# A change to a kernel

A Trainium2 kernel in raw Bass. Each change is traced through the code before it is run; then its result is given, and at the end why.

## The inputs

From the reference program:

~~~python
kernel_name = 'mk_gnn_preln_d1_gnn_r32_8086b9'
_drawn_inputs = setup_inputs
def setup_inputs(seed: int=0):
    np.random.seed(seed)
    _w = jnp.asarray
    def _rec_inputs():
        import jax
        import jax.numpy as jnp
        _gk = jax.random.key(seed)
        x = -0.000202 + 1 * jax.random.normal(jax.random.fold_in(_gk, 1), (50000, 128), jnp.float32)
        src = jax.random.randint(jax.random.fold_in(_gk, 2), (50000,), 0, 50000, jnp.int32)
        dst = jax.random.randint(jax.random.fold_in(_gk, 3), (50000,), 0, 50000, jnp.int32)
        _o = jnp.argsort(dst, stable=True)
        src = src[_o]
        dst = dst[_o]
        edge_attr_64 = 0.000155561 + 1.00019 * jax.random.normal(jax.random.fold_in(_gk, 11), (50000, 64), jnp.float32)
        return (x, src, dst, edge_attr_64)
    x, src, dst, edge_attr_64 = _rec_inputs()
    def _L0_gnn_setup():
        import jax, jax.numpy as jnp
        import numpy as np
        N_NODES, N_EDGES = (50000, 18750)
        NODE_DIM, EDGE_DIM = (128, 64)
        H, HD = (4, 32)
        key = jax.random.key(seed)
        k = jax.random.split(key, 6)
        node_features = jax.random.normal(k[0], (N_NODES, NODE_DIM), jnp.float32)
        edge_indices = jax.random.randint(k[1], (2, N_EDGES), 0, N_NODES, jnp.int32)
        edge_features = jax.random.normal(k[2], (N_EDGES, EDGE_DIM), jnp.float32)
        W_node = jax.random.normal(k[3], (H * HD, NODE_DIM), jnp.float32) / np.sqrt(NODE_DIM).astype(np.float32)
        W_edge = jax.random.normal(k[4], (H * HD, EDGE_DIM), jnp.float32) / np.sqrt(EDGE_DIM).astype(np.float32)
        a = jax.random.normal(k[5], (H, 3 * HD), jnp.float32)
        return {'node_features': node_features, 'edge_indices': edge_indices, 'edge_features': edge_features, 'W_node': W_node, 'W_edge': W_edge, 'a': a}
    _L0_gnn_all = _L0_gnn_setup()
    _L0_gnn_in = {k: v for k, v in _L0_gnn_all.items() if k in ('W_node', 'W_edge', 'a')}
    del _L0_gnn_all
    return {'x': x, 'src': src, 'dst': dst, 'edge_attr_64': edge_attr_64, 'L0_gnn_W_node': _L0_gnn_in['W_node'], 'L0_gnn_W_edge': _L0_gnn_in['W_edge'], 'L0_gnn_a': _L0_gnn_in['a']}
def setup_inputs(seed=0):
    import zlib
    import numpy as np
    out = dict(_drawn_inputs(seed))
    spreads = {}
    factors = {}
    for name, (base, spread) in spreads.items():
        noise = np.random.default_rng([zlib.crc32(name.encode()), seed]).standard_normal(out[name].shape)
        drawn = base * np.exp(spread * noise) if base else spread * noise
        out[name] = jnp.asarray(drawn.astype(out[name].dtype))
    for name, factor in factors.items():
        out[name] = (out[name] * factor).astype(out[name].dtype)
    return out
~~~

## The kernel

This version passes the check below. Parts that the changes do not touch are left out, as marked.

~~~python
import itertools
import concourse.bass as bass
from concourse import mybir
from contextlib import ExitStack
LOOP = 15
class Step:
    def __init__(self, turn, at):
        self.turn, self.at = turn, at
    def __add__(self, n):
        return Step(self.turn, self.at + n)
    def value(self, scale=1, plus=0):
        const = scale * self.at + plus
        return const if self.turn is None else self.turn * (LOOP * scale) + const
    def turns(self, ring, scale=1, plus=0):
        const = scale * (self.at // ring) + plus
        return const if self.turn is None else self.turn * (LOOP // ring * scale) + const
def gat_layer(nc, x, src, dst, edge, w_node, w_edge, att, out):
    f32, i32, bf16 = mybir.dt.float32, mybir.dt.int32, mybir.dt.bfloat16
    ALU, ACT, AX = mybir.AluOpType, mybir.ActivationFunctionType, mybir.AxisListType
    N, D = x.shape
    E, K = edge.shape
    H = att.shape[0]
    HD = D // H
    EPS = 1e-5
    NEWTON = 3
    P = 128
    NT = 100
    UNITS = N // NT
    GU = 4
    STEPS = UNITS // GU
    GB = 5
    BU = GU * GB
    BATCHES = STEPS // GB
    UH = BU * H
    LONG = 3 * GB
    BR = LONG // GB
    SHORT = 3
    TURNED, MULTIPLIED, WEIGHED, SUMMED = 1, 2, 2 * GB + 1, 2 * GB + 2
    HC = D + H
    UC, UP = 4, UNITS // 4
    BL = 125
    NB = E // BL
    BP, BC = 100, NB // 100
    assert UNITS * NT == N and STEPS * GU == UNITS and BATCHES * GB == STEPS and NB * BL == E
    assert UC * UP == UNITS and BP * BC == NB and 2 * K == P and D == P and N == E
    start_scratch = nc.dram_tensor("window_start_scratch", (UNITS,), i32, kind="Internal").ap()
    flag_scratch = nc.dram_tensor("same_as_before_scratch", (UNITS, H, P + 1), f32, kind="Internal").ap()
    rel_scratch = nc.dram_tensor("relative_node_scratch", (UNITS * P,), bf16, kind="Internal").ap()
    ctx = ExitStack()
    with ctx:
        def sb(name, shape, dt=f32):
            return ctx.enter_context(nc.sbuf_tensor(name, shape, dt))
        def pb(name, shape, dt=f32):
            return ctx.enter_context(nc.psum_tensor(name, shape, dt))
        def sem(name):
            return ctx.enter_context(nc.semaphore(name))
        ident = sb("ident", [P, P])
        node_iota = sb("node_iota", [P, NT])
        unit_node0 = sb("unit_node0", [UP, UC])
        ones = sb("ones", [P, P])
# ... lines 61 to 66 left out
        w_h = sb("w_h", [D, HC])
        w_tgt = sb("w_tgt", [D, H])
        w_edge2 = sb("w_edge2", [P, 2, H])
# ... lines 70 to 72 left out
        block = sb("block", [UP, UC])
# ... lines 74 to 81 left out
        dst_rel = sb("dst_rel", [UP, UC, P])
# ... lines 83 to 90 left out
        hs = sb("hs", [P, BR, BU, HC])
        o = sb("o", [NT, GB, GU, D])
        mask = sb("mask", [P, BR, BU, NT])
        rel_row = sb("rel_row", [NT, GB, GU, P], bf16)
        maskT = sb("maskT", [NT, BR, BU, P], bf16)
        moments = sb("moments", [P, BR, BU, 2, 2, 3])
        wcol = sb("wcol", [P, BR, BU, H])
        rstd = sb("rstd", [P, BR, BU, 2])
        flags = sb("flags", [UH, BR, P + 1])
        ef = sb("ef", [P, GB, GU, K])
        efT = sb("efT", [P, SHORT, 2, P])
        negmean2 = sb("negmean2", [P, SHORT, GU, 2])
        rs = sb("rs", [P, SHORT, GU, D])
        rn = sb("rn", [NT, SHORT, GU, D])
        rsT = sb("rsT", [D, SHORT, GU, P])
        rnT = sb("rnT", [D, SHORT, GU, NT])
# ... lines 107 to 115 left out
        z_a = sb("z_a", [P, BU, H])
        z_b = sb("z_b", [P, BU, H])
# ... lines 118 to 122 left out
        diff = sb("diff", [UH, P])
        ex = sb("ex", [UH, P])
        em = sb("em", [UH, P])
        cfwd = sb("cfwd", [UH, P])
        sfwd = sb("sfwd", [UH, P])
        rest = sb("rest", [UH, P])
        den = sb("den", [UH, P])
# ... lines 130 to 132 left out
        wrow = sb("wrow", [UH, P])
        p_src = pb("p_src", [P, GU, P])
        p_node = pb("p_node", [P, 512])
        p_z = pb("p_z", [P, 512])
        p_misc = pb("p_misc", [P, 512])
# ... lines 138 to 172 left out
        idx_ready, var4_ready, guess_ready, rstd_steps = sem("idx_ready"), sem("var4_ready"), sem("guess_ready"), sem("rstd_steps")
        tgt_steps, tgt3_ready, z3_done = sem("tgt_steps"), sem("tgt3_ready"), sem("z3_done")
        z_steps, z_ready, z_T, flag_steps = sem("z_steps"), sem("z_ready"), sem("z_T"), sem("flag_steps")
        max_steps, mseg_ready, diff_ready = sem("max_steps"), sem("mseg_ready"), sem("diff_ready")
        em_ready, ex_ready = sem("em_ready"), sem("ex_ready")
        sum_steps, wrow_ready, w_T, w_col = sem("sum_steps"), sem("wrow_ready"), sem("w_T"), sem("w_col")
        blockctx = ctx.enter_context(nc.Block())
        def pipeline(engine, step):
            head, last = SUMMED + LONG - 1, STEPS + SUMMED + 1
            turns = (STEPS - 1 - head) // LOOP
            for t in range(head):
                step(Step(None, t), t)
            with engine.Fori(0, turns) as turn:
                for t in range(head, head + LOOP):
                    step(Step(turn, t), t)
            for t in range(head + turns * LOOP, last):
                step(Step(None, t), t)
        def within(s, at_least=0):
            return s.turn is not None or at_least <= s.at < STEPS
        def wait(engine, semaphore, value):
            if not isinstance(value, int) or value > 0:
                engine.wait_ge(semaphore, value)
        def place(s):
            return (s.at // GB) % BR, slice(s.at % GB * GU, s.at % GB * GU + GU)
        @blockctx.sync
        def _(sp):
            sp.dma_start(dst_a[:, :], dst.rearrange("(p e) -> p e", p=BP)).then_inc(dst_loaded, 16)
            with nc.allow_non_contiguous_dma("the attention's vectors, once"):
                sp.dma_start(w_node_sb[:, :], w_node).then_inc(w_loaded, 16)
                for i in range(2):
                    sp.dma_start(w_edge_sb[:, i, :], w_edge).then_inc(w_loaded, 16)
                for h in range(H):
                    sp.dma_start(att_col[h * HD:(h + 1) * HD, :],
                                 att[h].rearrange("(k j) -> j k", k=3)).then_inc(w_loaded, 16)
                sp.wait_ge(firsts_ready, 1)
                sp.dma_start(start_scratch.rearrange("(c p) -> p c", c=UC), first_i[:, :]).then_inc(starts_stored, 16)
            sp.wait_ge(starts_stored, 16)
            sp.dma_start(starts[:, :], start_scratch.rearrange("(a u) -> a u", a=1)).then_inc(starts_loaded, 16)
            sp.wait_ge(relbf_ready, 1)
            sp.dma_start(rel_scratch.rearrange("(c p e) -> p c e", c=UC, p=UP), rel_bf[:, :, :]).then_inc(rel_stored, 16)
            sp.wait_ge(same_ready, 1)
            for h in range(H):
                sp.dma_start(flag_scratch[:, h, :].rearrange("(c p) e -> p c e", c=UC), same[:, :, :]).then_inc(same_stored, 16)
            sp.wait_ge(starts_loaded, 16)
            sp.wait_ge(same_stored, 16 * H)
            sp.wait_ge(rel_stored, 16)
            def load_nodes(s):
                b, us = place(s)
                wait(sp, sums_done, s.value(1, 1 - LONG))
                sp.dma_start(xn[:, b, us, :],
                             x[bass.ds(s.value(GU * NT), GU * NT), :].rearrange("(u n) d -> n u d", u=GU)
                             ).then_inc(node_loaded[s.at % LONG], 16)
            def load_edges(s):
                wait(sp, edge_T, s.value(1, 1 - GB))
                for u in range(GU):
                    start = sp.value_load(starts[0:1, bass.ds(s.value(GU, u), 1)], min_val=0, max_val=E - P)
                    sp.dma_start(ef[:, s.at % GB, u, :], edge[bass.ds(start, P), :]).then_inc(edge_loaded[s.at % GB], 16)
            def load_rows(s):
                wait(sp, maskT_ready, s.value(1, 1 - GB))
                sp.dma_start(rel_row[:, s.at % GB, :, :].rearrange("n u e -> n (u e)"),
                             rel_scratch[bass.ds(s.value(GU * P), GU * P)].unsqueeze(0).broadcast_to([NT, GU * P])
                             ).then_inc(rel_loaded[s.at % GB], 16)
            def load_flags(s):
                wait(sp, wrow_ready, s.turns(GB, 1, 1 - BR))
                sp.dma_start(flags[:, (s.at // GB) % BR, :],
                             flag_scratch[bass.ds(s.turns(GB, BU), BU), :, :].rearrange("u h e -> (u h) e")
                             ).then_inc(flags_loaded[(s.at // GB) % BR], 16)
            def step(t, at):
                for s in ([t, t + 1] if t.turn is None and at == 0 else []) + [t + 2]:
                    if within(s):
                        load_rows(s)
                        load_nodes(s)
                        load_edges(s)
                        if s.at % GB == 0:
                            load_flags(s)
                s = t + -SUMMED
                if within(s):
                    sp.wait_ge(out_ready, s.value(1, 1))
                    sp.dma_start(out[bass.ds(s.value(GU * NT), GU * NT), :].rearrange("(u n) d -> n u d", u=GU),
                                 o[:, s.at % GB, :, :]).then_inc(out_stored[s.at % GB], 16)
            pipeline(sp, step)
            for i in range(GB):
                sp.wait_ge(out_stored[i], 16 * len(range(i, STEPS, GB)))
        @blockctx.gpsimd
        def _(gp):
            nc.gpsimd.memset(ones[:, :], 1.0).then_inc(pool_const, 1)
            nc.gpsimd.iota(node_iota[:, :], pattern=[[1, NT]], base=0, channel_multiplier=0,
                           allow_small_or_imprecise_dtypes=True).then_inc(pool_const, 1)
            nc.gpsimd.iota(node_number[:, :], pattern=[[0, 1]], base=0, channel_multiplier=1,
                           allow_small_or_imprecise_dtypes=True).then_inc(pool_const, 1)
            nc.gpsimd.iota(unit_node0[:, :], pattern=[[NT * UP, UC]], base=0, channel_multiplier=NT,
                           allow_small_or_imprecise_dtypes=True).then_inc(pool_const, 1)
            gp.wait_ge(pool_const, 4)
            nc.gpsimd.affine_select(ident[:, :], ones[:, :], pattern=[[1, P]], compare_op=ALU.is_equal, fill=0.0,
                                    base=0, channel_multiplier=-1).then_inc(const_ready, 1)
            gp.wait_ge(blocks_ready, 1)
            for c in range(UC):
                gp.indirect_dma_start(out=block_row[:, c, :], out_offset=None, in_=dst.rearrange("(b e) -> b e", e=BL),
                                      in_offset=bass.IndirectOffsetOnAxis(ap=block_i[:, c:c + 1], axis=0)
                                      ).then_inc(blocks_loaded, 16)
            gp.wait_ge(firsts_ready, 1)
            for table, window, loaded in ((src, src_win, src_win_loaded), (dst, dst_win, dst_win_loaded)):
                for c in range(UC):
                    gp.indirect_dma_start(out=window[:, c, :], out_offset=None, in_=table.rearrange("(e a) -> e a", a=1),
                                          in_offset=bass.IndirectOffsetOnAxis(ap=first_i[:, c:c + 1], axis=0)
                                          ).then_inc(loaded, 16)
            def gather(s):
                b, us = place(s)
                wait(gp, idx_ready, s.turns(GB, 1, 1))
                wait(gp, src_relu, s.value(1, 1 - GB))
                gp.sem_inc(gathers_begun, 1)
                for i, u in enumerate(range(us.start, us.stop)):
                    gp.indirect_dma_start(out=xs[:, s.at % GB, i, :], out_offset=None, in_=x,
                                          in_offset=bass.IndirectOffsetOnAxis(ap=idx[:, b, u:u + 1], axis=0)
                                          ).then_inc(src_gathered[s.at % GB], 16)
            def step(t, at):
                if t.turn is None and at == 0:
                    for k in range(3):
                        gather(t + k)
                if within(t + 3):
                    gather(t + 3)
            pipeline(gp, step)
        @blockctx.vector
        def _(dve):
            dve.wait_ge(dst_loaded, 16)
            nc.vector.tensor_copy(pivot[:, :], dst_a[:, :].rearrange("p (c e) -> p c e", c=BC)[:, :, BL - 1]).then_inc(pivots_cast, 1)
            nc.vector.memset(moments[:, :, :, :, :, :].rearrange("p b u a c m -> p (b u a c m)"), 0.0)
            nc.vector.memset(headmask[:, :], 0.0).then_inc(pre, 1)
            dve.wait_ge(pre, 1)
            for h in range(H):
                last = nc.vector.memset(headmask[h * HD:(h + 1) * HD, h:h + 1], 1.0)
            last.then_inc(pre, 1)
            nc.vector.memset(w_edge2[:, :, :], 0.0).then_inc(pre, 1)
            dve.wait_ge(pre, 3)
            dve.wait_ge(w_loaded, 16 * (3 + H))
            for k in range(3):
                nc.vector.tensor_scalar(att_block[:, k, :], headmask[:, :], att_col[:, k:k + 1], None, ALU.mult).then_inc(att_blocks, 1)
            dve.wait_ge(pivots_spread, 1)
            dve.wait_ge(const_ready, 1)
# ... lines 312 to 334 left out
            nc.vector.tensor_tensor(dst_rel[:, :, :], dst_win[:, :, :],
                                    unit_node0[:, :].unsqueeze(2).broadcast_to([UP, UC, P]), ALU.subtract).then_inc(rel_ready, 1)
            dve.wait_ge(rel_ready, 1)
            nc.vector.tensor_copy(rel_bf[:, :, :], dst_rel[:, :, :]).then_inc(relbf_ready, 1)
            nc.vector.memset(same[:, :, :], 0.0).then_inc(pre, 1)
            dve.wait_ge(pre, 6 + 2 * UC)
            nc.vector.tensor_tensor(same[:, :, 1:P], dst_rel[:, :, 1:P], dst_rel[:, :, 0:P - 1], ALU.is_equal).then_inc(same_ready, 1)
            dve.wait_ge(rel_turned, 1)
            nc.vector.tensor_copy(rel_col[:, :], p_src[:, :, :].rearrange("p u e -> p (u e)")[:, 0:UNITS]).then_inc(cols_ready, 1)
            dve.wait_ge(w_products, 1)
            nc.vector.tensor_copy(w_h[:, :], p_h[:, 0, 0:HC]).then_inc(w_ready, 1)
            nc.vector.tensor_copy(w_tgt[:, :], p_h[:, 1, 0:H]).then_inc(w_ready, 1)
            nc.vector.tensor_copy(w_edge2[0:K, 0, :], p_h[0:K, 1, H:2 * H]).then_inc(w_ready, 1)
            nc.vector.tensor_copy(w_edge2[K:P, 1, :], p_h[K:P, 1, H:2 * H]).then_inc(w_ready, 1)
            dve.wait_ge(cols_ready, 2)
            def statistics(s, chain):
                b, us = place(s)
                dve.wait_ge(src_gathered[s.at % GB], s.turns(GB, 16 * GU, 16 * GU))
                flat = moments[:, b, :, :, :, :].rearrange("p u a c m -> p u a (c m)")
                for i, u in enumerate(range(us.start, us.stop)):
                    nc.vector.bn_stats(flat[:, u, 0, :], xs[:, s.at % GB, i, :]).then_inc(stats_raw, 1)
                    next(chain, None)
                dve.wait_ge(node_loaded[s.at % LONG], s.turns(LONG, 16, 16))
                for u in range(us.start, us.stop):
                    nc.vector.bn_stats(flat[0:NT, u, 1, :], xn[:, b, u, :]).then_inc(stats_raw, 1)
                    next(chain, None)
            def means(s):
# ... lines 362 to 365 left out
                nc.vector.scalar_tensor_tensor(negmean2[:, s.at % SHORT, :, :], half[:, :, :, 0, 1], -1.0, half[:, :, :, 1, 1],
                                               ALU.mult, ALU.subtract).then_inc(means_ready, 1)
            def masks(s, chain):
                b, us = place(s)
# ... lines 370 to 378 left out
            def weigh(s):
                b, us = place(s)
                dve.wait_ge(w_col, s.turns(GB, 1, 1))
                wait(dve, sums_done, s.value(1, 1 - SHORT))
                nc.vector.tensor_tensor(v[:, s.at % SHORT, :, :].rearrange("p u (h j) -> p u h j", h=H),
                                        hs[:, b, us, 0:D].rearrange("p u (h j) -> p u h j", h=H),
                                        wcol[:, b, us, :].unsqueeze(3).broadcast_to([P, GU, H, HD]),
                                        ALU.mult).then_inc(v_ready, 1)
            def batch_of(s):
                return (s.at // GB) % BR, s.turns(GB)
# ... lines 389 to 515 left out
            def step(t, at):
# ... lines 517 to 531 left out
                if within(t):
                    statistics(t, chain)
                    means(t)
                    if g == 0 and at > 0 and within(t + GB):
                        nc.vector.tensor_copy(idx[:, (at // GB + 1) % BR, :],
                                              src_col[:, bass.ds(t.turns(GB, BU, BU), BU)]).then_inc(idx_ready, 1)
                    if g == GB - 1:
                        chain = itertools.chain(chain, variances(t))
# ... lines 540 to 547 left out
                    segments(last_batch)
                for _ in chain:
                    pass
                if within(t + -WEIGHED):
                    weigh(t + -WEIGHED)
            pipeline(dve, step)
        @blockctx.scalar
        def _(act):
            def relu_rows(s):
                b, us = place(s)
                act.wait_ge(means_ready, s.value(1, 1))
                wait(act, src_T, s.value(1, 1 - SHORT))
                for i, u in enumerate(range(us.start, us.stop)):
                    last = nc.scalar.activation(rs[:, s.at % SHORT, i, :], xs[:, s.at % GB, i, :], ACT.Relu, scale=2.0, bias=negmean2[:, s.at % SHORT, i, 0:1])
                last.then_inc(src_relu, 1)
                wait(act, node_T, s.value(1, 1 - SHORT))
                for i, u in enumerate(range(us.start, us.stop)):
                    last = nc.scalar.activation(rn[:, s.at % SHORT, i, :], xn[:, b, u, :], ACT.Relu, scale=2.0, bias=negmean2[0:NT, s.at % SHORT, i, 1:2])
                last.then_inc(node_relu, 1)
            def step(t, at):
                g = at % GB
                if at >= GB and within(t + -GB + -g) and g == 4:
                    act.wait_ge(mseg_ready, t.turns(GB))
                    wait(act, wrow_ready, t.turns(GB, 1, -1))
                    nc.scalar.activation(em[:, :], mseg[:, :], ACT.Exp, scale=-1.0).then_inc(em_ready, 1)
                    act.wait_ge(diff_ready, t.turns(GB))
                    nc.scalar.activation(ex[:, :], diff[:, :], ACT.Exp).then_inc(ex_ready, 1)
                if within(t):
                    relu_rows(t)
                s = t + -SUMMED
                if within(s):
                    act.wait_ge(sums_done, s.value(1, 1))
                    wait(act, out_stored[s.at % GB], s.turns(GB, 16))
                    nc.scalar.copy(o[:, s.at % GB, :, :], p_out[0:NT, :, :]).then_inc(out_ready, 1)
                s = t + -MULTIPLIED
                if within(s):
                    b, us = place(s)
                    act.wait_ge(h_done, s.value(1, 1))
                    wait(act, v_ready, s.value(1, 1 - LONG))
                    nc.scalar.copy(hs[:, b, us, :].rearrange("p (q u) c -> p q u c", q=2), ph).then_inc(h_sb, 1)
                s = t + -TURNED
                if within(s):
                    act.wait_ge(edge_T, s.value(1, 1))
                    wait(act, edge_done, s.value(1, 1 - SHORT))
                    nc.scalar.copy(efT[:, s.at % SHORT, :, :], pe_T).then_inc(edge_T_sb, 1)
                    act.wait_ge(src_T, s.value(1, 1))
                    wait(act, h_done, s.value(1, 1 - SHORT))
                    nc.scalar.copy(rsT[:, s.at % SHORT, :, :], p_src[:, :, :]).then_inc(src_T_sb, 1)
                    act.wait_ge(node_T, s.value(1, 1))
                    wait(act, tgt_done, s.value(1, 1 - SHORT))
                    nc.scalar.copy(rnT[:, s.at % SHORT, :, :], pn).then_inc(node_T_sb, 1)
            pipeline(act, step)
        @blockctx.tensor
        def _(pe):
            pe.wait_ge(const_ready, 1)
            pe.wait_ge(pivots_cast, 1)
            for c in range(BC):
                last = nc.tensor.matmul(p_node[0:UP, c * BP:(c + 1) * BP], pivot[:, c:c + 1].broadcast_to([BP, UP]),
                                        ident[0:BP, 0:BP], start=True, stop=True)
            last.then_inc(pivots_spread, 1)
            pe.wait_ge(att_blocks, 3)
            nc.tensor.transpose(p_h[:, 0, 0:D], w_node_sb[:, :], ident[:, :])
            nc.tensor.matmul(p_h[:, 0, D:HC], w_node_sb[:, :], att_block[:, 0, :], start=True, stop=True)
            nc.tensor.matmul(p_h[:, 1, 0:H], w_node_sb[:, :], att_block[:, 1, :], start=True, stop=True)
            nc.tensor.matmul(p_h[:, 1, H:2 * H], w_edge_sb[:, :, :].rearrange("p a k -> p (a k)"), att_block[:, 2, :],
                             start=True, stop=True).then_inc(w_products, 1)
            pe.wait_ge(srcf_ready, 1)
            for c in range(UC):
                last = nc.tensor.transpose(p_z[:, c * UP:(c + 1) * UP],
                                           src_winf[:, c, :], ident[0:UP, 0:UP])
            last.then_inc(src_turned, 1)
            pe.wait_ge(rel_ready, 1)
            for c in range(UC):
                last = nc.tensor.transpose(p_src[:, :, :].rearrange("p u e -> p (u e)")[:, c * UP:(c + 1) * UP],
                                           dst_rel[:, c, :], ident[0:UP, 0:UP])
            last.then_inc(rel_turned, 1)
            pe.wait_ge(w_ready, 4)
            pe.wait_ge(cols_ready, 2)
            def sums(s):
                b, us = place(s)
                wait(pe, out_ready, s.value())
                pe.wait_ge(node_loaded[s.at % LONG], s.turns(LONG, 16, 16))
                pe.wait_ge(v_ready, s.value(1, 1))
                for i, u in enumerate(range(us.start, us.stop)):
                    nc.tensor.matmul(p_out[0:NT, i, :], ident[0:NT, 0:NT], xn[:, b, u, :], start=True, stop=False)
                    last = nc.tensor.matmul(p_out[0:NT, i, :], mask[:, b, u, :], v[:, s.at % SHORT, i, :], start=False, stop=True)
                last.then_inc(sums_done, 1)
            def products(s):
                b, us = place(s)
                pe.wait_ge(src_T_sb, s.value(1, 1))
                wait(pe, h_sb, s.value())
                for i in range(GU):
                    last = nc.tensor.matmul(ph[:, i // 2, i % 2, :], rsT[:, s.at % SHORT, i, :], w_h[:, :], start=True, stop=True)
                last.then_inc(h_done, 1)
                pe.wait_ge(edge_T_sb, s.value(1, 1))
                wait(pe, tgt_steps, s.turns(GB, 5, -4))
                for q in range(2):
# ... lines 645 to 670 left out
            def step(t, at):
# ... lines 672 to 676 left out
                if batch and g == 3:
                    pe.wait_ge(z_ready, t.turns(GB))
                    nc.tensor.transpose(pz_T, z_l[:, :, :].rearrange("p u h -> p (u h)"), ident[:, :]).then_inc(z_T, 1)
                if within(t + -MULTIPLIED):
                    products(t + -MULTIPLIED)
                if batch and g == 2:
                    pe.wait_ge(tgt3_ready, t.turns(GB))
                    pe.wait_ge(maskT_ready, t.turns(GB, GB))
                    wait(pe, w_col, t.turns(GB, 1, -1))
                    for u in range(BU):
                        last = nc.tensor.matmul(p_z3[:, u, :, :], maskT[:, b, u, :], tgt3[:, u, :, :], start=True, stop=True)
                    last.then_inc(z3_done, 1)
                if within(t + -TURNED):
                    transposes(t + -TURNED)
                if g == 0 and at >= 2 * GB and within(t + -2 * GB):
                    pe.wait_ge(wrow_ready, t.turns(GB, 1, -1))
                    nc.tensor.transpose(pw_c.rearrange("p u h -> p (u h)"), wrow[:, :], ident[0:UH, 0:UH]).then_inc(w_T, 1)
            pipeline(pe, step)
_INS = ['x', 'src', 'dst', 'edge_attr_64', 'L0_gnn_W_node', 'L0_gnn_W_edge', 'L0_gnn_a']
def kernel(**inputs):
    import numpy as _np
    import concourse.bacc as _bacc
    from concourse import mybir as _mybir
    from concourse.bass_utils import run_bass_kernel_spmd as _run
    nc = _bacc.Bacc("TRN2", target_bir_lowering=False, num_devices=1)
    arrays, args = {}, []
    for name in _INS:
        a = _np.ascontiguousarray(inputs[name])
        arrays[f"in_{name}_dram"] = a
        args.append(nc.dram_tensor(f"in_{name}_dram", a.shape, _mybir.dt.from_np(a.dtype), kind="ExternalInput").ap())
    out = nc.dram_tensor("out_0_dram", arrays["in_x_dram"].shape, _mybir.dt.float32, kind="ExternalOutput").ap()
    gat_layer(nc, *args, out)
    r = _run(nc, [arrays], core_ids=[0])
    return r.results[0]["out_0_dram"]
~~~

## The check

Each version is built for the chip and then run in the instruction-level simulator with its race detector on. The run must end, and the outputs must be finite and agree with the reference within bounds. A version can fail by a data race, a semaphore race, a deadlock, NaN or inf, wrong values, a read of memory that it has not written, or a refusal by the build. The simulator fills memory that was never written with NaN and refuses most reads of bytes that still belong to an earlier tile. The race detector takes semaphore waits and drains, with what follows from them, as order. Queue order serves between TensorE's matmuls and transposes, except in the row-tile case below; on another engine it does not order a compute instruction's write after an earlier compute instruction's read, whatever the distance. It also counts as data races, when nothing orders them, two engines on one PSUM bank and 32-partition quadrant, reads included; two matmuls from different row tiles of one tiling mode into one bank and quadrant; and two Pool instructions in which different Q7 cores both read or both write the same 16 partitions, the cores being counted from each operand's start partition. A wait on an engine's compute instruction covers its earlier compute instructions. Most reads of SBUF or PSUM bytes last written under another tensor's name are refused, padding included.

## Change 1, to the kernel above

~~~diff
--- before.py
+++ after.py
@@ -14,6 +14,276 @@
     def turns(self, ring, scale=1, plus=0):
         const = scale * (self.at // ring) + plus
         return const if self.turn is None else self.turn * (LOOP // ring * scale) + const
+def general_path(nc, x, src, dst, edge, out, flag, w_h, w_tgt, w_edge, ident, ones, ring, banks):
+    f32, i32 = mybir.dt.float32, mybir.dt.int32
+    ALU, ACT, AX = mybir.AluOpType, mybir.ActivationFunctionType, mybir.AxisListType
+    N, D = x.shape
+    E, K = edge.shape
+    H = w_tgt.shape[1]
+    HD = D // H
+    HC = D + H
+    EPS = 1e-5
+    NEWTON = 3
+    GT = 125
+    TILES = E // GT
+    assert TILES * GT == E and N == E
+    node_table = nc.dram_tensor("node_table_scratch", (N, HC + H), f32, kind="Internal").ap()
+    max_table = nc.dram_tensor("max_table_scratch", (N, H), f32, kind="Internal").ap()
+    sum_table = nc.dram_tensor("sum_table_scratch", (N, H + 1), f32, kind="Internal").ap()
+    att_scratch = nc.dram_tensor("attention_scratch", (E, H), f32, kind="Internal").ap()
+    exp_scratch = nc.dram_tensor("exponential_scratch", (E, H), f32, kind="Internal").ap()
+    ctx = ExitStack()
+    with ctx:
+        used = 0
+        def tile(width):
+            nonlocal used
+            used += width
+            return ring[0:GT, used - width:used]
+        def sem(name):
+            return ctx.enter_context(nc.semaphore(name))
+        rows, centred, squares, relu, relu_T = tile(D), tile(D), tile(D), tile(D), ring[0:D, 4 * D:4 * D + GT]
+        used += D
+        total, mean, square_sum, variance, rstd, root = (tile(1) for _ in range(6))
+        node_row, zeros = tile(HC + H), tile(H + 1)
+        src_id, dst_id, dst_ids = tile(1).bitcast(i32), tile(1).bitcast(i32), tile(GT).bitcast(i32)
+        dst_f, dst_fs, equal = tile(1), tile(GT), tile(GT)
+        feat, feat_T = tile(K), ring[0:K, used:used + GT]
+        used += GT
+        src_row, dst_row = tile(HC + H), tile(HC + H)
+        z_a, z_b, att, positive, tile_max, old_max, new_max = (tile(H) for _ in range(7))
+        spread, among = tile(H * GT), tile(H * GT)
+        diff, ex, em, old_sum, new_sum = tile(H), tile(H + 1), tile(H), tile(H + 1), tile(H + 1)
+        dst_max, less, rest, den, inverse, weight = tile(H), tile(1), tile(H), tile(H), tile(H), tile(H)
+        message, old_out, new_out = tile(D), tile(D), tile(D)
+        p_a, p_b = banks
+        spread_h, among_h = (t.rearrange("p (h e) -> p h e", h=H) for t in (spread, among))
+        rows_in, norm_steps, relu_ready = sem("g_rows_in"), sem("g_norm_steps"), sem("g_relu_ready")
+        relu_turned, turned_sb, node_done = sem("g_relu_turned"), sem("g_turned_sb"), sem("g_node_done")
+        row_ready, rows_out = sem("g_row_ready"), sem("g_rows_out")
+        constants = sem("g_constants")
+        a_begun, b_begun, c_begun = sem("a_begun"), sem("b_begun"), sem("c_begun")
+        a_in, a_gathered, a_steps, feat_turned, feat_sb = sem("a_in"), sem("a_gathered"), sem("a_steps"), sem("a_feat_turned"), sem("a_feat_sb")
+        a_edge_done, att_ready, spread_ready, spread_done = sem("a_edge_done"), sem("a_att_ready"), sem("a_spread_ready"), sem("a_spread_done")
+        new_max_ready, max_out, att_out = sem("a_new_max_ready"), sem("a_max_out"), sem("a_att_out")
+        b_in, b_gathered, b_steps, b_diff, b_exp = sem("b_in"), sem("b_gathered"), sem("b_steps"), sem("b_diff"), sem("b_exp")
+        b_summed, new_sum_ready, sum_out, exp_out = sem("b_summed"), sem("b_new_sum_ready"), sem("b_sum_out"), sem("b_exp_out")
+        c_in, c_gathered, c_steps, c_exp, c_message = sem("c_in"), sem("c_gathered"), sem("c_steps"), sem("c_exp"), sem("c_message")
+        c_summed, new_out_ready, out_written = sem("c_summed"), sem("c_new_out_ready"), sem("c_out_written")
+        block = ctx.enter_context(nc.Block())
+        def applies(engine):
+            return engine.If(engine.value_load(flag[0:1, 0:1], min_val=0, max_val=1) < 1)
+        @block.sync
+        def _(sp):
+            with applies(sp):
+                sp.wait_ge(constants, 1)
+                with sp.Fori(0, TILES) as t:
+                    here = bass.ds(t * GT, GT)
+                    sp.wait_ge(rows_out, t * (4 * 16))
+                    sp.dma_start(rows, x[here, :]).then_inc(rows_in, 16)
+                    sp.dma_start(max_table[here, :], zeros[:, 0:H]).then_inc(rows_out, 16)
+                    sp.dma_start(sum_table[here, :], zeros).then_inc(rows_out, 16)
+                    sp.wait_ge(rows_in, t * 16 + 16)
+                    sp.dma_start(out[here, :], rows).then_inc(rows_out, 16)
+                    sp.wait_ge(row_ready, t + 1)
+                    sp.dma_start(node_table[here, :], node_row).then_inc(rows_out, 16)
+                sp.wait_ge(rows_out, TILES * 4 * 16)
+                def load_ids(t, loaded):
+                    here = bass.ds(t * GT, GT)
+                    sp.dma_start(src_id, src[here].unsqueeze(1)).then_inc(loaded, 16)
+                    sp.dma_start(dst_id, dst[here].unsqueeze(1)).then_inc(loaded, 16)
+                    sp.dma_start(dst_ids, dst[here].unsqueeze(0).broadcast_to([GT, GT])).then_inc(loaded, 16)
+                    return here
+                with sp.Fori(0, TILES) as t:
+                    sp.wait_ge(max_out, t * 16)
+                    sp.wait_ge(att_out, t * 16)
+                    here = load_ids(t, a_in)
+                    sp.dma_start(feat, edge[here, :]).then_inc(a_in, 16)
+                    sp.wait_ge(att_ready, t + 1)
+                    sp.dma_start(att_scratch[here, :], att).then_inc(att_out, 16)
+                sp.wait_ge(max_out, TILES * 16)
+                sp.wait_ge(att_out, TILES * 16)
+                with sp.Fori(0, TILES) as t:
+                    sp.wait_ge(sum_out, t * 16)
+                    sp.wait_ge(exp_out, t * 16)
+                    here = load_ids(t, b_in)
+                    sp.dma_start(att, att_scratch[here, :]).then_inc(b_in, 16)
+                    sp.wait_ge(b_exp, t + 1)
+                    sp.dma_start(exp_scratch[here, :], ex[:, 0:H]).then_inc(exp_out, 16)
+                sp.wait_ge(sum_out, TILES * 16)
+                sp.wait_ge(exp_out, TILES * 16)
+                with sp.Fori(0, TILES) as t:
+                    sp.wait_ge(out_written, t * 16)
+                    here = load_ids(t, c_in)
+                    sp.dma_start(ex[:, 0:H], exp_scratch[here, :]).then_inc(c_in, 16)
+                sp.wait_ge(out_written, TILES * 16)
+        @block.gpsimd
+        def _(gp):
+            def gather(tile, table, ids, gathered):
+                gp.indirect_dma_start(out=tile, out_offset=None, in_=table,
+                                      in_offset=bass.IndirectOffsetOnAxis(ap=ids, axis=0)).then_inc(gathered, 16)
+            def scatter(table, tile, ids, written):
+                gp.indirect_dma_start(out=table, out_offset=bass.IndirectOffsetOnAxis(ap=ids, axis=0), in_=tile,
+                                      in_offset=None).then_inc(written, 16)
+            with applies(gp):
+                with gp.Fori(0, TILES) as t:
+                    gp.wait_ge(a_in, t * (4 * 16) + 4 * 16)
+                    gp.sem_inc(a_begun, 1)
+                    gather(src_row, node_table, src_id, a_gathered)
+                    gather(dst_row, node_table, dst_id, a_gathered)
+                    gather(old_max, max_table, dst_id, a_gathered)
+                    gp.wait_ge(new_max_ready, t + 1)
+                    gp.sem_inc(a_begun, 1)
+                    scatter(max_table, new_max, dst_id, max_out)
+                with gp.Fori(0, TILES) as t:
+                    gp.wait_ge(b_in, t * (4 * 16) + 4 * 16)
+                    gp.sem_inc(b_begun, 1)
+                    gather(dst_max, max_table, dst_id, b_gathered)
+                    gather(old_sum, sum_table, dst_id, b_gathered)
+                    gp.wait_ge(new_sum_ready, t + 1)
+                    gp.sem_inc(b_begun, 1)
+                    scatter(sum_table, new_sum, dst_id, sum_out)
+                with gp.Fori(0, TILES) as t:
+                    gp.wait_ge(c_in, t * (4 * 16) + 4 * 16)
+                    gp.sem_inc(c_begun, 1)
+                    gather(src_row, node_table, src_id, c_gathered)
+                    gather(dst_max, max_table, dst_id, c_gathered)
+                    gather(old_sum, sum_table, dst_id, c_gathered)
+                    gather(old_out, out, dst_id, c_gathered)
+                    gp.wait_ge(new_out_ready, t + 1)
+                    gp.sem_inc(c_begun, 1)
+                    scatter(out, new_out, dst_id, out_written)
+        @block.vector
+        def _(dve):
+            def same_destination(t, steps, k):
+                nc.vector.tensor_copy(dst_f, dst_id).then_inc(steps, 1)
+                nc.vector.tensor_copy(dst_fs, dst_ids).then_inc(steps, 1)
+                dve.wait_ge(steps, k(2))
+                nc.vector.tensor_scalar(equal, dst_fs, dst_f, None, ALU.is_equal).then_inc(steps, 1)
+            with applies(dve):
+                nc.vector.memset(zeros, 0.0).then_inc(constants, 1)
+                nc.vector.memset(ex[:, H:H + 1], 1.0).then_inc(constants, 1)
+                dve.wait_ge(constants, 2)
+                with dve.Fori(0, TILES) as t:
+                    k = lambda n: t * (8 + 3 * NEWTON) + n
+                    dve.wait_ge(rows_in, t * 16 + 16)
+                    nc.vector.tensor_reduce(total, rows, axis=AX.X, op=ALU.add).then_inc(norm_steps, 1)
+                    dve.wait_ge(norm_steps, k(1))
+                    nc.vector.tensor_scalar(mean, total, 1.0 / D, None, ALU.mult).then_inc(norm_steps, 1)
+                    dve.wait_ge(norm_steps, k(2))
+                    nc.vector.tensor_scalar(centred, rows, mean, None, ALU.subtract).then_inc(norm_steps, 1)
+                    dve.wait_ge(norm_steps, k(3))
+                    nc.vector.tensor_tensor(squares, centred, centred, ALU.mult).then_inc(norm_steps, 1)
+                    dve.wait_ge(norm_steps, k(4))
+                    nc.vector.tensor_reduce(square_sum, squares, axis=AX.X, op=ALU.add).then_inc(norm_steps, 1)
+                    dve.wait_ge(norm_steps, k(5))
+                    nc.vector.tensor_scalar(variance, square_sum, 1.0 / D, EPS, ALU.mult, ALU.add).then_inc(norm_steps, 1)
+                    dve.wait_ge(norm_steps, k(6))
+                    nc.vector.tensor_scalar(rstd.bitcast(i32), variance.bitcast(i32), -0.5, float(0x5F3759DF),
+                                            ALU.mult, ALU.add).then_inc(norm_steps, 1)
+                    for i in range(NEWTON):
+                        dve.wait_ge(norm_steps, k(7 + 3 * i))
+                        nc.vector.tensor_tensor(root, rstd, rstd, ALU.mult).then_inc(norm_steps, 1)
+                        dve.wait_ge(norm_steps, k(8 + 3 * i))
+                        nc.vector.scalar_tensor_tensor(root, root, -0.5, variance, ALU.mult, ALU.mult).then_inc(norm_steps, 1)
+                        dve.wait_ge(norm_steps, k(9 + 3 * i))
+                        nc.vector.scalar_tensor_tensor(rstd, root, 1.5, rstd, ALU.add, ALU.mult).then_inc(norm_steps, 1)
+                    dve.wait_ge(norm_steps, k(7 + 3 * NEWTON))
+                    nc.vector.tensor_scalar(centred, centred, rstd, None, ALU.mult).then_inc(norm_steps, 1)
+                    dve.wait_ge(norm_steps, k(8 + 3 * NEWTON))
+                    nc.vector.tensor_scalar(relu, centred, 0.0, None, ALU.max).then_inc(relu_ready, 1)
+                    dve.wait_ge(relu_turned, t + 1)
+                    nc.vector.tensor_copy(relu_T, p_a[0:D, 0:GT]).then_inc(turned_sb, 1)
+                    dve.wait_ge(node_done, t + 1)
+                    nc.vector.tensor_copy(node_row, p_b[0:GT, 0:HC + H]).then_inc(row_ready, 1)
+                with dve.Fori(0, TILES) as t:
+                    k = lambda n: t * 9 + n
+                    dve.wait_ge(a_in, t * (4 * 16) + 4 * 16)
+                    same_destination(t, a_steps, k)
+                    dve.wait_ge(feat_turned, t + 1)
+                    nc.vector.tensor_copy(feat_T, p_a[0:K, 0:GT]).then_inc(feat_sb, 1)
+                    dve.wait_ge(a_gathered, t * (3 * 16) + 3 * 16)
+                    nc.vector.tensor_tensor(z_a, src_row[:, D:HC], dst_row[:, HC:HC + H], ALU.add).then_inc(a_steps, 1)
+                    dve.wait_ge(a_edge_done, t + 1)
+                    dve.wait_ge(a_steps, k(4))
+                    nc.vector.tensor_tensor(z_b, z_a, p_b[0:GT, 0:H], ALU.add).then_inc(a_steps, 1)
+                    dve.wait_ge(a_steps, k(5))
+                    nc.vector.scalar_tensor_tensor(att, z_b, 0.2, z_b, ALU.mult, ALU.max).then_inc(att_ready, 1)
+                    dve.wait_ge(att_ready, t + 1)
+                    nc.vector.tensor_scalar(positive, att, 0.0, None, ALU.max).then_inc(a_steps, 1)
+                    dve.wait_ge(a_steps, k(6))
+                    nc.vector.tensor_tensor(spread_h, ident[0:GT, 0:GT].unsqueeze(1).broadcast_to([GT, H, GT]),
+                                            positive.unsqueeze(2).broadcast_to([GT, H, GT]), ALU.mult).then_inc(spread_ready, 1)
+                    dve.wait_ge(spread_done, t + 1)
+                    dve.wait_ge(a_steps, k(6))
+                    nc.vector.tensor_tensor(among_h, p_a[0:GT, 0:H * GT].rearrange("p (h e) -> p h e", h=H),
+                                            equal.unsqueeze(1).broadcast_to([GT, H, GT]), ALU.mult).then_inc(a_steps, 1)
+                    dve.wait_ge(a_steps, k(7))
+                    nc.vector.tensor_reduce(tile_max, among_h, axis=AX.X, op=ALU.max).then_inc(a_steps, 1)
+                    dve.wait_ge(a_steps, k(8))
+                    nc.vector.tensor_tensor(new_max, tile_max, old_max, ALU.max).then_inc(a_steps, 1)
+                    dve.wait_ge(a_steps, k(9))
+                    dve.sem_inc(new_max_ready, 1)
+                with dve.Fori(0, TILES) as t:
+                    k = lambda n: t * 3 + n
+                    dve.wait_ge(b_in, t * (4 * 16) + 4 * 16)
+                    same_destination(t, b_steps, k)
+                    dve.wait_ge(b_gathered, t * (2 * 16) + 2 * 16)
+                    dve.wait_ge(b_steps, k(3))
+                    nc.vector.tensor_tensor(diff, att, dst_max, ALU.subtract).then_inc(b_diff, 1)
+                    dve.wait_ge(b_summed, t + 1)
+                    nc.vector.tensor_tensor(new_sum, old_sum, p_a[0:GT, 0:H + 1], ALU.add).then_inc(new_sum_ready, 1)
+                with dve.Fori(0, TILES) as t:
+                    k = lambda n: t * 8 + n
+                    dve.wait_ge(c_in, t * (4 * 16) + 4 * 16)
+                    same_destination(t, c_steps, k)
+                    dve.wait_ge(c_gathered, t * (4 * 16) + 4 * 16)
+                    nc.vector.tensor_scalar(less, old_sum[:, H:H + 1], float(E), None, ALU.subtract).then_inc(c_steps, 1)
+                    dve.wait_ge(c_exp, t + 1)
+                    dve.wait_ge(c_steps, k(4))
+                    nc.vector.tensor_scalar(rest, em, less, None, ALU.mult).then_inc(c_steps, 1)
+                    dve.wait_ge(c_steps, k(5))
+                    nc.vector.tensor_tensor(den, old_sum[:, 0:H], rest, ALU.subtract).then_inc(c_steps, 1)
+                    dve.wait_ge(c_steps, k(6))
+                    nc.vector.reciprocal(inverse, den).then_inc(c_steps, 1)
+                    dve.wait_ge(c_steps, k(7))
+                    nc.vector.tensor_tensor(weight, ex[:, 0:H], inverse, ALU.mult).then_inc(c_steps, 1)
+                    dve.wait_ge(c_steps, k(8))
+                    nc.vector.tensor_tensor(message.rearrange("p (h j) -> p h j", h=H),
+                                            src_row[:, 0:D].rearrange("p (h j) -> p h j", h=H),
+                                            weight.unsqueeze(2).broadcast_to([GT, H, HD]), ALU.mult).then_inc(c_message, 1)
+                    dve.wait_ge(c_summed, t + 1)
+                    nc.vector.tensor_tensor(new_out, old_out, p_a[0:GT, 0:D], ALU.add).then_inc(new_out_ready, 1)
+        @block.scalar
+        def _(act):
+            with applies(act):
+                with act.Fori(0, TILES) as t:
+                    act.wait_ge(b_diff, t + 1)
+                    nc.scalar.activation(ex[:, 0:H], diff, ACT.Exp).then_inc(b_exp, 1)
+                with act.Fori(0, TILES) as t:
+                    act.wait_ge(c_gathered, t * (4 * 16) + 4 * 16)
+                    nc.scalar.activation(em, dst_max, ACT.Exp, scale=-1.0).then_inc(c_exp, 1)
+        @block.tensor
+        def _(pe):
+            with applies(pe):
+                with pe.Fori(0, TILES) as t:
+                    pe.wait_ge(relu_ready, t + 1)
+                    nc.tensor.transpose(p_a[0:D, 0:GT], relu, ident[0:GT, 0:GT]).then_inc(relu_turned, 1)
+                    pe.wait_ge(turned_sb, t + 1)
+                    nc.tensor.matmul(p_b[0:GT, 0:HC], relu_T, w_h, start=True, stop=True)
+                    nc.tensor.matmul(p_b[0:GT, HC:HC + H], relu_T, w_tgt, start=True, stop=True).then_inc(node_done, 1)
+                with pe.Fori(0, TILES) as t:
+                    pe.wait_ge(a_in, t * (4 * 16) + 4 * 16)
+                    nc.tensor.transpose(p_a[0:K, 0:GT], feat, ident[0:GT, 0:GT]).then_inc(feat_turned, 1)
+                    pe.wait_ge(feat_sb, t + 1)
+                    nc.tensor.matmul(p_b[0:GT, 0:H], feat_T, w_edge, start=True, stop=True).then_inc(a_edge_done, 1)
+                    pe.wait_ge(spread_ready, t + 1)
+                    nc.tensor.matmul(p_a[0:GT, 0:H * GT], ones[0:GT, 0:GT], spread, start=True, stop=True).then_inc(spread_done, 1)
+                with pe.Fori(0, TILES) as t:
+                    pe.wait_ge(b_exp, t + 1)
+                    nc.tensor.matmul(p_a[0:GT, 0:H + 1], equal, ex, start=True, stop=True).then_inc(b_summed, 1)
+                with pe.Fori(0, TILES) as t:
+                    pe.wait_ge(c_message, t + 1)
+                    nc.tensor.matmul(p_a[0:GT, 0:D], equal, message, start=True, stop=True).then_inc(c_summed, 1)
 def gat_layer(nc, x, src, dst, edge, w_node, w_edge, att, out):
     f32, i32, bf16 = mybir.dt.float32, mybir.dt.int32, mybir.dt.bfloat16
     ALU, ACT, AX = mybir.AluOpType, mybir.ActivationFunctionType, mybir.AxisListType
@@ -97,6 +367,15 @@
         wcol = sb("wcol", [P, BR, BU, H])
         rstd = sb("rstd", [P, BR, BU, 2])
         flags = sb("flags", [UH, BR, P + 1])
+        early = hs[:, :, :, :].rearrange("p b u c -> p (b u c)")
+        order = early[0:UP, 0:UC * (P - 1)].rearrange("p (c e) -> p c e", c=UC)
+        inside = early[0:UP, UC * P:2 * UC * P]
+        inversions = sb("inversions", [UP, 1])
+        from_first = sb("from_first", [UP, 1])
+        past_last = sb("past_last", [UP, 1])
+        held = sb("held", [UP, 1])
+        all_held = sb("all_held", [1, 1])
+        windows_hold = sb("windows_hold", [1, 1], i32)
         ef = sb("ef", [P, GB, GU, K])
         efT = sb("efT", [P, SHORT, 2, P])
         negmean2 = sb("negmean2", [P, SHORT, GU, 2])
@@ -176,7 +455,10 @@
         max_steps, mseg_ready, diff_ready = sem("max_steps"), sem("mseg_ready"), sem("diff_ready")
         em_ready, ex_ready = sem("em_ready"), sem("ex_ready")
         sum_steps, wrow_ready, w_T, w_col = sem("sum_steps"), sem("wrow_ready"), sem("w_T"), sem("w_col")
-        blockctx = ctx.enter_context(nc.Block())
+        held_steps, held_ready, held_summed, holds_ready = (sem("held_steps"), sem("held_ready"), sem("held_summed"),
+                                                            sem("holds_ready"))
+        windows = ExitStack()
+        windows_path = windows.enter_context(nc.Block())
         def pipeline(engine, step):
             head, last = SUMMED + LONG - 1, STEPS + SUMMED + 1
             turns = (STEPS - 1 - head) // LOOP
@@ -194,7 +476,7 @@
                 engine.wait_ge(semaphore, value)
         def place(s):
             return (s.at // GB) % BR, slice(s.at % GB * GU, s.at % GB * GU + GU)
-        @blockctx.sync
+        @windows_path.sync
         def _(sp):
             sp.dma_start(dst_a[:, :], dst.rearrange("(p e) -> p e", p=BP)).then_inc(dst_loaded, 16)
             with nc.allow_non_contiguous_dma("the attention's vectors, once"):
@@ -253,7 +535,7 @@
             pipeline(sp, step)
             for i in range(GB):
                 sp.wait_ge(out_stored[i], 16 * len(range(i, STEPS, GB)))
-        @blockctx.gpsimd
+        @windows_path.gpsimd
         def _(gp):
             nc.gpsimd.memset(ones[:, :], 1.0).then_inc(pool_const, 1)
             nc.gpsimd.iota(node_iota[:, :], pattern=[[1, NT]], base=0, channel_multiplier=0,
@@ -292,7 +574,7 @@
                 if within(t + 3):
                     gather(t + 3)
             pipeline(gp, step)
-        @blockctx.vector
+        @windows_path.vector
         def _(dve):
             dve.wait_ge(dst_loaded, 16)
             nc.vector.tensor_copy(pivot[:, :], dst_a[:, :].rearrange("p (c e) -> p c e", c=BC)[:, :, BL - 1]).then_inc(pivots_cast, 1)
@@ -341,12 +623,26 @@
             nc.vector.tensor_tensor(same[:, :, 1:P], dst_rel[:, :, 1:P], dst_rel[:, :, 0:P - 1], ALU.is_equal).then_inc(same_ready, 1)
             dve.wait_ge(rel_turned, 1)
             nc.vector.tensor_copy(rel_col[:, :], p_src[:, :, :].rearrange("p u e -> p (u e)")[:, 0:UNITS]).then_inc(cols_ready, 1)
+            flat = dst_rel[:, :, :].rearrange("p c e -> p (c e)")
+            nc.vector.tensor_scalar(inside[:, :], flat, 0.0, 0.0, ALU.is_ge, ALU.add, accum_out=from_first[:, :]).then_inc(held_steps, 1)
+            nc.vector.tensor_tensor(order[:, :, :], dst_rel[:, :, 1:P], dst_rel[:, :, 0:P - 1], ALU.is_lt).then_inc(held_steps, 1)
+            dve.wait_ge(held_steps, 2)
+            nc.vector.tensor_scalar(inside[:, :], flat, float(NT), 0.0, ALU.is_ge, ALU.add, accum_out=past_last[:, :]).then_inc(held_steps, 1)
+            nc.vector.tensor_reduce(inversions[:, :], order[:, :, :].rearrange("p c e -> p (c e)"), axis=AX.X, op=ALU.add).then_inc(held_steps, 1)
+            dve.wait_ge(held_steps, 4)
+            nc.vector.tensor_tensor(held[:, :], from_first[:, :], past_last[:, :], ALU.subtract).then_inc(held_steps, 1)
+            dve.wait_ge(held_steps, 5)
+            nc.vector.tensor_tensor(held[:, :], held[:, :], inversions[:, :], ALU.subtract).then_inc(held_ready, 1)
             dve.wait_ge(w_products, 1)
             nc.vector.tensor_copy(w_h[:, :], p_h[:, 0, 0:HC]).then_inc(w_ready, 1)
             nc.vector.tensor_copy(w_tgt[:, :], p_h[:, 1, 0:H]).then_inc(w_ready, 1)
             nc.vector.tensor_copy(w_edge2[0:K, 0, :], p_h[0:K, 1, H:2 * H]).then_inc(w_ready, 1)
             nc.vector.tensor_copy(w_edge2[K:P, 1, :], p_h[K:P, 1, H:2 * H]).then_inc(w_ready, 1)
             dve.wait_ge(cols_ready, 2)
+            dve.wait_ge(held_summed, 1)
+            nc.vector.tensor_copy(all_held[:, :], p_node[0:1, 0:1]).then_inc(held_steps, 1)
+            dve.wait_ge(held_steps, 6)
+            nc.vector.tensor_scalar(windows_hold[:, :], all_held[:, :], float(E), None, ALU.is_equal).then_inc(holds_ready, 1)
             def statistics(s, chain):
                 b, us = place(s)
                 dve.wait_ge(src_gathered[s.at % GB], s.turns(GB, 16 * GU, 16 * GU))
@@ -551,7 +847,7 @@
                 if within(t + -WEIGHED):
                     weigh(t + -WEIGHED)
             pipeline(dve, step)
-        @blockctx.scalar
+        @windows_path.scalar
         def _(act):
             def relu_rows(s):
                 b, us = place(s)
@@ -597,7 +893,7 @@
                     wait(act, tgt_done, s.value(1, 1 - SHORT))
                     nc.scalar.copy(rnT[:, s.at % SHORT, :, :], pn).then_inc(node_T_sb, 1)
             pipeline(act, step)
-        @blockctx.tensor
+        @windows_path.tensor
         def _(pe):
             pe.wait_ge(const_ready, 1)
             pe.wait_ge(pivots_cast, 1)
@@ -621,8 +917,11 @@
                 last = nc.tensor.transpose(p_src[:, :, :].rearrange("p u e -> p (u e)")[:, c * UP:(c + 1) * UP],
                                            dst_rel[:, c, :], ident[0:UP, 0:UP])
             last.then_inc(rel_turned, 1)
+            pe.wait_ge(held_ready, 1)
+            nc.tensor.matmul(p_node[0:1, 0:1], held[:, :], ones[0:UP, 0:1], start=True, stop=True).then_inc(held_summed, 1)
             pe.wait_ge(w_ready, 4)
             pe.wait_ge(cols_ready, 2)
+            pe.wait_ge(holds_ready, 1)
             def sums(s):
                 b, us = place(s)
                 wait(pe, out_ready, s.value())
@@ -692,6 +991,9 @@
                     pe.wait_ge(wrow_ready, t.turns(GB, 1, -1))
                     nc.tensor.transpose(pw_c.rearrange("p u h -> p (u h)"), wrow[:, :], ident[0:UH, 0:UH]).then_inc(w_T, 1)
             pipeline(pe, step)
+        windows.close()
+        general_path(nc, x, src, dst, edge, out, windows_hold, w_h[:, :], w_tgt[:, :], w_edge2[0:K, 0, :], ident, ones,
+                     hs[:, :, :, :].rearrange("p b u c -> p (b u c)"), (p_node, p_misc))
 _INS = ['x', 'src', 'dst', 'edge_attr_64', 'L0_gnn_W_node', 'L0_gnn_W_edge', 'L0_gnn_a']
 def kernel(**inputs):
     import numpy as _np
~~~

### Trace

**Step 1. The diff in order.**
- `general_path` is new: five DRAM scratch tables, tiles cut from `ring`, 41 semaphores, banks `p_a`/`p_b`, and a second `nc.Block`, with every engine's body under `applies(engine)`.
- `gat_layer` gains `early`, `order` and `inside` as views of `hs`, six small SBUF tensors and four semaphores. The block moves into its own `ExitStack`, and its decorators are renamed.
- DVE setup gains a window test: eight instructions ending in `windows_hold`.
- PE gains one matmul into `p_node[0:1, 0:1]`, with waits on `held_ready` and `holds_ready`.
- The end gains `windows.close()` and the `general_path` call, with `hs` as the ring and `(p_node, p_misc)` as banks.

**Step 2. Does the scratch in `hs` fit, and is it ordered against ACT's use?** `hs` holds 3*20*132 = 7920 floats per partition. `order` takes columns 0..507 (4*127) and `inside` takes 512..1023, so they are disjoint. Both are fully written before any read, under the name `hs`. ACT first writes `hs` after `act.wait_ge(h_done, 1)`. That increment follows PE's `pe.wait_ge(holds_ready, 1)`, and `holds_ready` sits on DVE's last new instruction. A wait on an engine's compute instruction covers its earlier compute instructions, so the chain DVE, PE, ACT orders the reuse.

**Step 3. DVE neighbours.** The Trainium skill's VectorE page warns that the DRAIN does not make a same-engine read-after-write safe, so each dependency needs a wait.
- `held_steps` reaches 2 after the first `inside` write and the `order` write.
- `dve.wait_ge(held_steps, 2)` precedes the second write of `inside` and the reduce of `order`.
- Count 4 precedes the read of `from_first` and `past_last`. Count 5 precedes the in-place update of `held`, which also reads `inversions`, covered by 4.
- Count 6 precedes the read of `all_held`.

`dst_rel` was finished earlier under `rel_ready`, and PE only reads it. Every hazard has its wait.

**Step 4. Operand shapes and types.** `flat` is [125, 512] f32 and `inside` is [125, 512]. Each `accum_out` is [125, 1] f32, with `ALU.add` of 0.0 as second operation, giving a count. `order` is [125, 4, 127], matching both slices of `dst_rel`. The matmul has lhsT [125, 1] and rhs [125, 1], so its output is [1, 1] in PSUM. `tensor_copy` takes one PSUM input. `windows_hold` is an i32 in SBUF receiving 0 or 1. All are legal.

**Step 5. Can the added waits deadlock?** PE issues `rel_turned` and then waits for `held_ready`. DVE passes `rel_turned`, runs the test and raises `held_ready` without needing anything later from PE. It then waits for `w_products`, which PE issued earlier, raises `w_ready` to 4, and waits for `held_summed`. PE's matmul needs only `held_ready`. PE next waits on `w_ready`, `cols_ready` and `holds_ready`, all raised by DVE with no further PE work. There is no cycle.

**Step 6. Bank `p_node`.** Its earlier printed writer is the pivot spread, read by DVE in a left-out region before `rel_ready`, hence before `held_ready`. The new matmul is ordered after that read. DVE's read waits for `held_summed`, and PE's next pipeline write comes after `holds_ready`.

Could DVE's copies of `p_h` collide during the matmul? The declaration of `p_h` is left out. In the passing code PE writes `p_h` after only `att_blocks`, which DVE raises before its `pivots_spread` wait. Sharing `p_node` would have put that write against DVE's pivot reading. So `p_h` lies elsewhere, and no conflict follows.

**Step 7. What does the flag become?** `held` counts window entries with relative node in [0, 100), less inversions, and the total must equal 50000. `dst` is sorted by `setup_inputs`, so inversions are 0. Entries from a neighbouring unit fall below 0 or at 100 and above. The total is therefore 50000 exactly when every unit of 100 nodes has at most 128 edges. The mean is 100 with a spread near 10, so an overflow somewhere is conceivable in a random draw. However, the window path keeps 128 edges per unit and would drop the rest, yet it passes. The flag is most likely 1, and all integers here are exact in f32. The left-out search for `first_i` is not guessed at.

**Step 8. Reads of the flag.** `engine.value_load(flag[0:1, 0:1], min_val=0, max_val=1)` runs on five engines after `windows.close()`. Even apart from any block barrier there are chains back to `holds_ready`:
- PE waited on it directly.
- ACT and SP follow through `h_done`, `sums_done` and `out_ready`.
- Pool follows through later `idx_ready` increments, issued by DVE afterwards.
- DVE follows through `sums_done` in `weigh`.

No reader sees unwritten bytes.

**Step 9. General path, build legality.** Tile widths add up as 640 for the first five, 787 through `zeros`, 1165 through `equal`, 1354 after `feat_T`, 1654 before `spread`, 2654 after `among`, and 3082 at the end. That is under 7920. The matmul outputs are 132+4, 125, 500, 5 and 128 columns, each within 512. `spread_h` and `among_h` are [125, 4, 125], the latter with one PSUM input. Id loads are [125, 1] rows with unit step. The indirect DMAs are on Pool. The 45 new semaphores join a partly left-out set against the 256 on the core, of which some are reserved, and the printed ones leave room.

**Step 10. General path, if it ran.** `norm_steps` advances 17 per tile, and `k` uses 8+9 = 17. `a_steps` advances 9, `b_steps` 3 and `c_steps` 8, each matching its multiplier. `rows_out` on the first trip waits for 0, a middle trip t=200 waits for 12800, and the end waits for 25600 = 400*64. At t=399, `a_in` needs 399*64+64 = 25600, which is four loads per tile. `sp.wait_ge(constants, 1)` is met by the `zeros` memset first, since DVE is strict FIFO. Scatter duplicates carry equal values within a tile, because max and sum are formed over `equal`. The counts are consistent.

**Step 11. Weighing.** No fault was found in the printed lines. The riskiest new access is the reuse of `hs` as early scratch, closed by `pe.wait_ge(holds_ready, 1)` ahead of the first `h_done`. What remains is the builder's handling of `If` and `value_load` on all five engines, and the small chance that the draw takes the general path. The forecast is a pass.

Verdict before the run: it passes the check (chance of passing: 77 in 100).

### Result

The version passed the check.

## Why change 1 passed

A near version was refused by the build:

~~~text
AssertionError: ran out of SBUF while allocating tensor wrow (dt.float32[80, 128]); need 512B, have 416B (base=228928, top=229344)
  line 1009, in kernel: gat_layer(nc, *args, out)
  line 411, in gat_layer: wrow = sb("wrow", [UH, P])
  line 322, in sb: return ctx.enter_context(nc.sbuf_tensor(name, shape, dt))
~~~

From that version to this one:

~~~diff
--- before.py
+++ after.py
@@ -368,6 +368,7 @@
         rstd = sb("rstd", [P, BR, BU, 2])
         flags = sb("flags", [UH, BR, P + 1])
-        order = sb("order", [UP, UC, P - 1])
-        inside = sb("inside", [UP, UC * P])
+        early = hs[:, :, :, :].rearrange("p b u c -> p (b u c)")
+        order = early[0:UP, 0:UC * (P - 1)].rearrange("p (c e) -> p c e", c=UC)
+        inside = early[0:UP, UC * P:2 * UC * P]
         inversions = sb("inversions", [UP, 1])
         from_first = sb("from_first", [UP, 1])
@@ -458,5 +459,5 @@
                                                             sem("holds_ready"))
         windows = ExitStack()
-        block = windows.enter_context(nc.Block())
+        windows_path = windows.enter_context(nc.Block())
         def pipeline(engine, step):
             head, last = SUMMED + LONG - 1, STEPS + SUMMED + 1
@@ -476,5 +477,5 @@
         def place(s):
             return (s.at // GB) % BR, slice(s.at % GB * GU, s.at % GB * GU + GU)
-        @block.sync
+        @windows_path.sync
         def _(sp):
             sp.dma_start(dst_a[:, :], dst.rearrange("(p e) -> p e", p=BP)).then_inc(dst_loaded, 16)
@@ -535,5 +536,5 @@
             for i in range(GB):
                 sp.wait_ge(out_stored[i], 16 * len(range(i, STEPS, GB)))
-        @block.gpsimd
+        @windows_path.gpsimd
         def _(gp):
             nc.gpsimd.memset(ones[:, :], 1.0).then_inc(pool_const, 1)
@@ -574,5 +575,5 @@
                     gather(t + 3)
             pipeline(gp, step)
-        @block.vector
+        @windows_path.vector
         def _(dve):
             dve.wait_ge(dst_loaded, 16)
@@ -847,5 +848,5 @@
                     weigh(t + -WEIGHED)
             pipeline(dve, step)
-        @block.scalar
+        @windows_path.scalar
         def _(act):
             def relu_rows(s):
@@ -893,5 +894,5 @@
                     nc.scalar.copy(rnT[:, s.at % SHORT, :, :], pn).then_inc(node_T_sb, 1)
             pipeline(act, step)
-        @block.tensor
+        @windows_path.tensor
         def _(pe):
             pe.wait_ge(const_ready, 1)
~~~

The tightest place is SBUF space. The near version gave `order` and `inside` their own tensors: 4*127*4 = 2032 B and 4*128*4 = 2048 B per partition, 4080 B together. Its build stopped at `wrow`, which needs 512 B where 416 B remained, so it was 96 B short. Here `early = hs[:, :, :, :].rearrange("p b u c -> p (b u c)")` makes both views of `hs` and takes no new space. The deciding rule, the SBUF top of 229344, comes from the message.

Reuse then needs order. `hs` has 7920 floats per partition; the views take columns 0 to 507 and 512 to 1023, written before read under the name `hs`. ACT's first write of `hs` waits for `h_done`, which PE raises only after `pe.wait_ge(holds_ready, 1)`; that increment is on DVE's last new setup instruction, and a wait covers earlier ones. `general_path` also carves its 3082 columns out of `hs`, after `windows.close()`.

The other hunks rename `block`, which in the near version rebound the tensor `block = sb("block", [UP, UC])`. The near build stopped before that line; its effect was not run, and the tensor's uses are left out.

On a chip. No chip run of this version is shown, and a pass in the simulator leaves that open.

The trace in hindsight. Step 2 decided the ordering: it found the views disjoint and closed the reuse with `pe.wait_ge(holds_ready, 1)`. Step 9 is inexact in one detail: it calls the id loads [125, 1] rows, which holds for `src_id` and `dst_id`, but `dst_ids` is loaded as a [125, 125] broadcast; the build took all three. The gap is space: step 2 asks whether the scratch fits in `hs`, but no step asks why it sits there, and SBUF was 96 B short in the near version. The rename was listed in step 1 and not examined.

Step 6 rests partly on the left-out reader of the pivot spread and declaration of `p_h`. Step 7 rests on the left-out search and guesses that the flag is "most likely 1". The pass settles step 11's doubt about building `If` and `value_load`; it does not show which path ran.

To carry over. When a change adds setup scratch to a kernel whose SBUF is nearly full, check whether the scratch is a new tensor or a view of a later buffer, and for a view find the wait that holds back that buffer's first pipeline write.
